# A change to a kernel

A Trainium2 kernel in Tile. Each change is traced through the code before it is run; then its result is given, and at the end why.

## The inputs

From the reference program:

~~~python
kernel_name = 'mk_conv_attn_hybrid_d2_conv_nhwc384_2615e8'
~~~

The reference program's inputs, by name, type and shape:

~~~text
x: float32 [4, 32, 32, 384]
L0_conv_w_q: float32 [384, 384]
L0_conv_b_q: float32 [384]
L0_conv_w_off0: float32 [3, 3, 64, 384]
L0_conv_b_off0: float32 [384]
L0_conv_ln_g: float32 [384]
L0_conv_ln_b: float32 [384]
L0_conv_w_offp: float32 [64, 2]
L0_conv_w_k: float32 [384, 384]
L0_conv_b_k: float32 [384]
L0_conv_w_v: float32 [384, 384]
L0_conv_b_v: float32 [384]
L0_conv_w_out: float32 [384, 384]
L0_conv_b_out: float32 [384]
L0_conv_rpe: float32 [63, 63, 6]
L1_attn_qkv_w: float32 [384, 1152]
L1_attn_qkv_b: float32 [1152]
L1_attn_proj_w: float32 [384, 384]
L1_attn_proj_b: float32 [384]
L1_attn_lambda_k1: float32 [12, 32]
L1_attn_lambda_v1: float32 [12, 32]
L1_attn_lambda_k2: float32 [12, 32]
L1_attn_lambda_v2: float32 [12, 32]
L1_ffn_gate_w: float32 [384, 4]
L1_ffn_gate_b: float32 [4]
L1_ffn_w1: float32 [4, 384, 1536]
L1_ffn_b1: float32 [4, 1536]
L1_ffn_w2: float32 [4, 1536, 384]
L1_ffn_b2: float32 [4, 384]
~~~

## The kernel

This version passes the check below. Parts that the changes do not touch are left out, as marked.

~~~python
import math
from contextlib import ExitStack
import numpy as np
import concourse.bass as bass
import concourse.tile as tile
from concourse import mybir
from concourse.masks import make_identity
from concourse._compat import with_exitstack
F32 = mybir.dt.float32
I32 = mybir.dt.int32
AF = mybir.ActivationFunctionType
ALU = mybir.AluOpType
AX = mybir.AxisListType
PSUM = bass.MemoryType.PSUM
DRAM = bass.MemoryType.DRAM
P = 128
B, HI, WI, NC = 4, 32, 32, 384
N = HI * WI
NB = N // P
CK = NC // P
G, GC = 6, 64
# ... lines 22 to 27 left out
WIN = 33
WROWS = 33
H1, D1 = 12, 32
E_N, HID = 4, 1536
# ... lines 32 to 35 left out
N_BLK = sum(p[2] for p in PHASES)
def bc(ap, axis, n):
    dims = [list(d) for d in ap.ap]
    dims.insert(axis, [0, n])
    return bass.AP(ap.tensor, ap.offset, dims)
# ... lines 41 to 49 left out
):
    nc = tc.nc
    ctx.enter_context(nc.allow_non_contiguous_dma(reason="images and small vectors"))
    dram = ctx.enter_context(tc.tile_pool(name="dram", bufs=1, space=DRAM))
    const = ctx.enter_context(tc.tile_pool(name="const", bufs=1))
    out_t = out.rearrange("b h w c -> b (h w) c")
    out_r = out.rearrange("b h w c -> (b h w) c")
    xs_in = x.rearrange("b h w c -> b (h w) c")
    ident = const.tile([P, P], F32, tag="ident", name="ident")
# ... lines 59 to 61 left out
    BK, BV, BQ, BO = CK, 2 * CK, 3 * CK, 4 * CK
    B1 = BO + G
    NROW = B1 + E_N * HC
    cols = const.tile([P, NROW], F32, tag="cols", name="cols")
    ab_ctx = ExitStack()
    ab = ab_ctx.enter_context(tc.tile_pool(name="ab", bufs=1, side="right"))
    bw = [ab.tile([P, NB, G, 4], F32, tag=f"bw{b}", name=f"bw{b}") for b in range(B)]
    widx = [ab.tile([P, NB, G], I32, tag=f"widx{b}", name=f"widx{b}") for b in range(B)]
    q_d = [dram.tile([CK, P, N], F32, tag=f"q_d{b}", name=f"q_d{b}") for b in range(B)]
    k_d = [dram.tile([CK, P, N], F32, tag=f"k_d{b}", name=f"k_d{b}") for b in range(B)]
    v_d = [dram.tile([N, NC], F32, tag=f"v_d{b}", name=f"v_d{b}") for b in range(B)]
    img = [dram.tile([G * NPIX, 2 * GC], F32, tag=f"img{b}", name=f"img{b}") for b in range(B)]
    x1_d = [dram.tile([N, NC], F32, tag=f"x1_d{b}", name=f"x1_d{b}") for b in range(B)]
# ... lines 75 to 92 left out
    with tc.tile_pool(name="a_w", bufs=1) as aw, tc.tile_pool(name="a_1", bufs=1) as a1, tc.tile_pool(
        name="a_2", bufs=2
    ) as a2, tc.tile_pool(name="a_s", bufs=2) as asm, tc.tile_pool(
        name="a_mm", bufs=4, space=PSUM
    ) as pmm, tc.tile_pool(name="a_tr", bufs=2, space=PSUM) as ptr, tc.tile_pool(
        name="a_st", bufs=2, space=PSUM
    ) as pst:
# ... lines 100 to 105 left out
        for at, src, n in (
            (0, b_q, CK),
            (BK, b_k, CK),
            (BV, b_v, CK),
            (BQ, qkv_b[0:NC], CK),
        ):
# ... lines 112 to 128 left out
        for g in range(G):
            r0 = (g % 2) * GC
# ... lines 131 to 215 left out
        def front(b):
            xt = xin[b]
            inv = 1.0 / (N * (NC // 32))
            def group_mean(src, name):
                ps = pst.tile([P, 512], F32, tag="st", name=f"ps_{name}")
                for k in range(NB):
                    r0 = 32 * (k % 4)
# ... lines 223 to 229 left out
                ps = pst.tile([P, 512], F32, tag="st", name=f"ps2_{name}")
# ... lines 231 to 243 left out
                t = a2.tile([P, NB // 2, NC], F32, tag="half", bufs=1, name=f"sq{b}_{f}")
# ... lines 245 to 247 left out
            va = group_mean(lambda k: sq[k // 4][:, k % 4, :], f"gvar{b}")
            r = rstd_of(asm, va, 1e-5, [P, 32], f"grstd{b}")
            nc.vector.tensor_tensor(by_group(xn), by_group(xn), of_group(r), ALU.mult)
            yield
            xnT = a1.tile([P, CK, N], F32, tag="T", name=f"xnT{b}")
            for k0 in range(0, NB, 4):
                transposed(xnT[:, :, k0 * P : (k0 + 4) * P], xn[:, k0 : k0 + 4, :], f"xn{b}_{k0}")
            yield
            qpad = a1.tile([P, CK, WP, WP], F32, tag="qpad", name=f"qpad{b}")
            nc.gpsimd.memset(qpad, 0.0)
            for c in range(CK):
                for f in range(2):
                    ps = pmm.tile([P, 512], F32, tag="mm", name=f"psq{b}_{c}_{f}")
                    for cc in range(CK):
                        nc.tensor.matmul(
                            ps,
# ... lines 264 to 268 left out
                    nc.scalar.activation(
                        qpad[:, c, 1 + 16 * f : 17 + 16 * f, 1 : WP - 1],
                        ps.rearrange("p (y x) -> p y x", x=WI),
                        AF.Identity,
                        bias=cols[:, c : c + 1],
                    )
                    qt = a2.tile([P, 512], F32, tag="kt", name=f"qt{b}_{c}_{f}")
                    nc.scalar.activation(qt, ps, AF.Identity, bias=cols[:, c : c + 1])
                    nc.sync.dma_start(q_d[b][c][:, f * 512 : (f + 1) * 512], qt)
                yield
            iv = image(b).rearrange("g y x e c -> y x e g c")
            for k in range(NB):
                for r4 in range(4):
                    for e in range(2):
                        nc.sync.dma_start(
                            iv[1 + 4 * k + r4 - e, 1 : WP - 1, e, :, :],
                            xn[32 * r4 : 32 * r4 + 32, k, :].rearrange("p (g c) -> p g c", c=GC),
                        )
            yield
            o = a1.tile([P, NB, NC], F32, tag="o", name=f"o{b}")
            oh = o.rearrange("p (f j) c -> p j f c", f=2)
            for c in range(CK):
                ps = [pmm.tile([P, 512], F32, tag="mm", name=f"pso{b}_{c}_{s}") for s in range(2)]
                for t in range(9):
                    dy, dx = divmod(t, 3)
                    for s in range(2):
                        half = slice(s * GC, (s + 1) * GC)
                        for f in range(2):
                            nc.tensor.matmul(
                                ps[s][f * GC : (f + 1) * GC, :],
                                wc[half, t, c, :],
                                qpad[half, c, 16 * f + dy : 16 * f + dy + 16, dx : dx + WI],
# ... lines 301 to 303 left out
                yield
                for s in range(2):
                    at = BO + 2 * c + s
                    oT = a2.tile([P, 512], F32, tag="oT", name=f"oT{b}_{c}_{s}")
                    nc.scalar.activation(oT, ps[s], AF.Identity, bias=cols[:, at : at + 1])
                    pt = ptr.tile([P, 512], F32, tag="tr", name=f"pt_o{b}_{c}_{s}")
                    for j in range(4):
                        nc.tensor.transpose(
                            pt[:, j * P : (j + 1) * P], oT[:, j * P : (j + 1) * P], ident
                        )
                    c0 = c * P + s * GC
                    nc.scalar.copy(
                        oh[:, :, :, c0 : c0 + GC], pt.rearrange("p (j f c) -> p j f c", j=4, f=2)
                    )
                yield
            mv = asm.tile([P, NB, 2], F32, tag="mv", name=f"omv{b}")
            for k in range(NB):
                st = asm.tile([P, 6], F32, tag="bn", name=f"obn{b}_{k}")
                nc.vector.bn_stats(st, o[:, k, :])
                nc.vector.bn_aggr(mv[:, k, :], st)
            normed[b] = o, mv
        def tail(b):
# ... lines 326 to 329 left out
            for k in range(NB):
                nc.scalar.activation(
                    o[:, k, :], o[:, k, :], AF.Identity, scale=r[:, k : k + 1], bias=mr[:, k : k + 1]
                )
            nc.vector.tensor_tensor(o, o, bc(lng[:, :], 1, NB), ALU.mult)
            nc.vector.tensor_tensor(o, o, bc(lnb[:, :], 1, NB), ALU.add)
            nc.scalar.activation(o, o, AF.Gelu)
            yield
            off = asm.tile([P, NB, G, 2], F32, tag="off", name=f"off{b}")
            for t in range(2):
                for f in range(2):
                    blocks = slice(4 * f, 4 * f + 4)
                    pr = a2.tile([P, NB // 2, NC], F32, tag="half", bufs=1, name=f"pr{b}_{t}_{f}")
                    nc.vector.tensor_tensor(
                        pr.rearrange("p k (g c) -> p (k g) c", c=GC),
                        o[:, blocks, :].rearrange("p k (g c) -> p (k g) c", c=GC),
                        bc(wp[:, :, t], 1, NB // 2 * G),
                        ALU.mult,
                    )
                    nc.vector.tensor_reduce(
                        off[:, blocks, :, t], pr.rearrange("p k (g c) -> p k g c", c=GC), AX.X, ALU.add
                    )
            yield
            nc.scalar.activation(off, off, AF.Tanh)
            pos = asm.tile([P, NB, G, 2], F32, tag="pos", name=f"pos{b}")
            nc.vector.tensor_scalar(pos, off, HI / 2.0, None, ALU.mult)
            nc.vector.tensor_tensor(pos, pos, bc(ref[:, :, :], 2, G), ALU.add)
# ... lines 357 to 364 left out
            nc.vector.tensor_scalar(w, pos, 0.5, None, ALU.add)
# ... lines 366 to 383 left out
            nc.vector.tensor_tensor(ad, ad, bc(base[:, 0, :], 1, NB), ALU.add)
# ... lines 385 to 387 left out
            nc.vector.tensor_scalar(s, pos, -1.0, 1.0, ALU.mult, ALU.add)
# ... lines 389 to 392 left out
            for t, at in ((1, 0), (0, 2)):
                nc.vector.tensor_scalar(bw[b][:, :, :, at], s[:, :, :, t], -1.0, 1.0, ALU.mult, ALU.add)
                nc.vector.tensor_copy(bw[b][:, :, :, at + 1], s[:, :, :, t])
# ... lines 396 to 398 left out
            nc.vector.tensor_tensor(ad, ad, bc(base[:, 1, :], 1, NB), ALU.add)
            nc.vector.tensor_copy(widx[b], ad)
            img_b = img[b][:, :]
            for f in range(2):
                xs = a2.tile([P, NB // 2, NC], F32, tag="xs", name=f"xs{b}_{f}")
                for k4 in range(4):
                    k = 4 * f + k4
                    ga = a2.tile([P, G, 2, 2 * GC], F32, tag="ga", name=f"ga{b}_{k}")
                    for g in range(G):
                        nc.gpsimd.indirect_dma_start(
# ... lines 409 to 411 left out
                            in_offset=bass.IndirectOffsetOnAxis(ap=pidx[:, k, g : g + 1], axis=0),
                        )
                    nc.vector.tensor_tensor(
                        ga.rearrange("p g s (e c) -> p (g s e) c", c=GC),
                        ga.rearrange("p g s (e c) -> p (g s e) c", c=GC),
                        bc(w4[:, k].rearrange("p g s e -> p (g s e)"), 2, GC),
                        ALU.mult,
                    )
                    d = a2.tile([P, G, 2 * GC], F32, tag="d", name=f"d{b}_{k}")
                    nc.vector.tensor_tensor(d, ga[:, :, 0, :], ga[:, :, 1, :], ALU.add)
                    xk = xs[:, k4, :].rearrange("p (g c) -> p g c", c=GC)
                    nc.vector.tensor_tensor(xk, d[:, :, :GC], d[:, :, GC:], ALU.add)
                    yield
                xsT = a2.tile([P, CK, 512], F32, tag="xsT", name=f"xsT{b}_{f}")
                transposed(xsT, xs, f"xs{b}_{f}")
                for c in range(CK):
                    ps = pmm.tile([P, 512], F32, tag="mm", name=f"psk{b}_{c}_{f}")
                    for cc in range(CK):
                        nc.tensor.matmul(
                            ps,
# ... lines 432 to 436 left out
                    kt = a2.tile([P, 512], F32, tag="kt", name=f"kt{b}_{c}_{f}")
                    nc.scalar.activation(
                        kt, ps, AF.Identity, scale=GC**-0.5, bias=cols[:, BK + c : BK + c + 1]
                    )
                    nc.sync.dma_start(k_d[b][c][:, f * 512 : (f + 1) * 512], kt)
                for k4 in range(4):
                    k = 4 * f + k4
                    ps = pmm.tile([P, 512], F32, tag="mm", name=f"psv{b}_{k}")
                    for cc in range(CK):
                        nc.tensor.matmul(
                            ps[:, :NC],
                            xsT[:, cc, k4 * P : (k4 + 1) * P],
                            wv[:, cc, :],
                            start=(cc == 0),
                            stop=(cc == CK - 1),
                        )
                    vt = a2.tile([P, NC], F32, tag="vt", name=f"vt{b}_{k}")
                    nc.scalar.copy(vt, ps[:, :NC])
                    nc.sync.dma_start(v_d[b][k * P : (k + 1) * P, :], vt)
                yield
        normed = {}
        for b in range(B + 1):
            ahead = front(b) if b < B else iter(())
            behind = tail(b - 1) if b > 0 else iter(())
            left = True
            while left:
                left = False
                for part in (ahead, ahead, behind):
                    left = next(part, part) is not part or left
    early_ctx = ExitStack()
    early = early_ctx.enter_context(tc.tile_pool(name="early", bufs=1))
    x0 = early.tile([P, NB, NC], F32, tag="x0", name="xr0")
    qkvw = early.tile([P, CK, 3 * NC], F32, tag="qkvw", name="qkvw")
    bkv = early.tile([P, 2 * NC], F32, tag="bkv", name="bkv")
    def load_early():
        nc.sync.dma_start(x0, x1_d[0].rearrange("(k p) c -> p k c", p=P))
        nc.sync.dma_start(qkvw, qkv_w.rearrange("(a p) d -> p a d", p=P))
# ... lines 474 to 480 stand in the diff
    ) as by, tc.tile_pool(name="b_ps", bufs=1, space=PSUM) as bps:
        wo = bwp.tile([P, CK, NC], F32, tag="wo", name="wo")
        nc.scalar.dma_start(wo, w_out.rearrange("(a p) d -> p a d", p=P))
        bo = bwp.tile([P, NC], F32, tag="bo", name="bo")
        row_bcast(bo, b_out)
        va = []
        for par in range(2):
            t = bwp.tile([P, NB, P], F32, tag=f"va{par}", name=f"va{par}")
            r0 = (1 - par) * GC
            nc.gpsimd.memset(t[:, :, r0 : r0 + GC], 1.0)
            va.append(t)
        table_ap = table[:, :]
# ... lines 493 to 499 stand in the diff
            nc.sync.dma_start(
# ... lines 501 to 522 stand in the diff
                        out_offset=None,
# ... lines 524 to 703 stand in the diff
    for b in range(1, B):
        t = xpool.tile([P, NB, NC], F32, tag=f"x{b}", name=f"xr{b}")
        xb.append(t)
    cw = early_ctx.enter_context(tc.tile_pool(name="c_w", bufs=1))
    projw = cw.tile([P, CK, NC], F32, tag="projw", name="projw")
    nc.sync.dma_start(projw, proj_w.rearrange("(a p) d -> p a d", p=P))
    bproj = cw.tile([P, NC], F32, tag="bproj", name="bproj")
    nc.sync.dma_start(bproj, bc(proj_b, 0, P))
    gm = cw.tile([P, CK, P], F32, tag="gm", name="gm")
    nc.sync.dma_start(gm, bc(c_gauss, 1, CK))
    lam = []
    for n, (lk, lv) in enumerate(((lam_k1, lam_v1), (lam_k2, lam_v2))):
        lt = []
        for src in (lk, lv):
            t = cw.tile([P, CK, D1], F32, tag=f"lam{len(lt)}", name=f"lam{n}_{len(lt)}")
            for c in range(CK):
                nc.sync.dma_start(t[:, c, :], bc(src[4 * c : 4 * c + 4, :], 1, D1))
            lt.append(t)
        nc.vector.tensor_tensor(lt[0], lt[0], lt[1], ALU.mult)
        s = cw.tile([P, CK], F32, tag=f"lams{n}", name=f"lams{n}")
        nc.vector.tensor_reduce(s, lt[0], AX.X, ALU.add)
        nc.scalar.activation(s, s, AF.Exp)
        lam.append(s)
    lf = cw.tile([P, CK], F32, tag="lf", name="lf")
    nc.vector.tensor_tensor(lf, lam[0], lam[1], ALU.subtract)
    lam_init = 0.8 - 0.6 * math.exp(-0.3 * (2 - 1))
    nc.vector.tensor_scalar(lf, lf, lam_init, None, ALU.add)
    nc.vector.tensor_scalar(lf, lf, -1.0, 1.0, ALU.mult, ALU.add)
    nc.vector.tensor_tensor(gm, gm, bc(lf[:, :], 2, P), ALU.mult)
    for b in range(1, B):
        nc.sync.dma_start(xb[b], x1_d[b].rearrange("(k p) c -> p k c", p=P))
    dw0 = ctx.enter_context(tc.tile_pool(name="d_w0", bufs=1, side="right"))
    ds0 = ctx.enter_context(tc.tile_pool(name="d_s0", bufs=1, side="right"))
    rt = ctx.enter_context(tc.tile_pool(name="rt", bufs=1, side="right"))
    tri = rt.tile([P, P], F32, tag="tri", name="tri")
    nc.gpsimd.affine_select(
        tri, ones, pattern=[[1, P]], compare_op=ALU.is_gt, fill=0.0, base=0, channel_multiplier=-1
# ... lines 741 to 748 left out
    for b in range(B):
        for s_ in range(2):
            for j in range(2):
                nc.vector.tensor_scalar(ent[b][:, :, s_, j], tok, float(b * N), None, ALU.add)
            nc.vector.memset(ent[b][:, :, s_, 3], 0.0)
    run = rt.tile([P, E_N], F32, tag="run", name="run")
    at = rt.tile([P, E_N], F32, tag="at", name="at")
    for e in range(E_N):
        nc.gpsimd.memset(run[:, e : e + 1], float(e * CAP))
        nc.gpsimd.memset(at[:, e : e + 1], float(e * CAP))
# ... lines 759 to 763 left out
    def apart(group, i_, reason):
        tc.declare_no_dep(i_.ins, group=group, reason=reason)
        tc.add_to_no_dep_group(group, i_.ins)
    blocks = [(b, size) for b, size, n in PHASES for _ in range(n)]
    SP = [mybir.EngineType.SP]
    def fetch(i, pool, small):
        b, size = blocks[i]
        why = "the table is made of clipped counts"
        e = nc.values_load(
            btab[0:1, i, 0:1], engines=SP, min_val=0, max_val=E_N - 1,
            skip_runtime_bounds_check_because=why,
        )
        r = nc.values_load(
            btab[0:1, i, 1:2], engines=SP, min_val=0, max_val=ROWS - size,
# ... lines 778 to 780 left out
        nc.sync.dma_start(
            en[:, : size // P, :], tab_d[bass.DynSlice(r, size), :].rearrange("(p k) c -> p k c", p=P)
# ... lines 783 to 786 left out
        for k in range(size // P):
            nc.gpsimd.indirect_dma_start(
                out=xr[:, k, :],
                out_offset=None,
                in_=tn_d[: (b + 1) * N, :],
                in_offset=bass.IndirectOffsetOnAxis(ap=ei[:, k, 0:1], axis=0),
            )
        t1 = pool.tile([P, CK, HID], F32, tag="w1", name=f"w1_{i}")
        nc.sync.dma_start(
            t1, w1[bass.DynSlice(e, 1)].rearrange("o (a p) d -> p (o a) d", p=P)
        )
        t2 = pool.tile([P, HC, NC], F32, tag="w2", name=f"w2_{i}")
        nc.sync.dma_start(
            t2, w2[bass.DynSlice(e, 1)].rearrange("o (a p) d -> p (o a) d", p=P)
        )
        c1_ = small.tile([P, HC], F32, tag="b1c", name=f"b1c{i}")
        nc.sync.dma_start(c1_, b1_d[bass.DynSlice(e, 1)].rearrange("o p a -> (o p) a"))
        r2 = small.tile([P, NC], F32, tag="b2r", name=f"b2r{i}")
        nc.sync.dma_start(r2, bc(b2[bass.DynSlice(e, 1)].rearrange("o c -> (o c)"), 0, P))
        return dict(size=size, en=en, ei=ei, xr=xr, w1=t1, w2=t2, b1=c1_, b2=r2)
    def turn(d, i, pool, dtr):
        d["xT"] = xT = pool.tile([P, CK, 512], F32, tag="dxT", name=f"d_xT{i}")
        for c in range(CK):
            pt = dtr.tile([P, 512], F32, tag="tr", name=f"e_tr{i}_{c}")
            for k in range(d["size"] // P):
                nc.tensor.transpose(
                    pt[:, k * P : (k + 1) * P], d["xr"][:, k, c * P : (c + 1) * P], ident
                )
            nc.vector.tensor_copy(xT[:, c, : d["size"]], pt[:, : d["size"]])
    def layer_norm(pool, small, b, name):
        mv = small.tile([P, NB, 2], F32, tag="mv", name=f"{name}mv{b}")
        for k in range(NB):
            st = small.tile([P, 6], F32, tag="bn", name=f"{name}bn{b}_{k}")
            nc.vector.bn_stats(st, xb[b][:, k, :])
            nc.vector.bn_aggr(mv[:, k, :], st)
        r = rstd_of(small, mv[:, :, 1], 1e-5, [P, NB], f"{name}r{b}")
        for k in range(NB):
# ... lines 824 to 827 left out
            yield k, t
    with tc.tile_pool(name="c_1", bufs=1) as c1, tc.tile_pool(name="c_2", bufs=2) as c2, tc.tile_pool(
        name="c_s", bufs=2
    ) as cs, tc.tile_pool(name="c_tr", bufs=2, space=PSUM) as ctr, tc.tile_pool(
        name="c_mm", bufs=4, space=PSUM
    ) as cmm, tc.tile_pool(name="c_a", bufs=1, space=PSUM) as ca, tc.tile_pool(
        name="c_g", bufs=1, space=PSUM
    ) as cg:
        def gate(b):
# ... lines 837 to 840 left out
            for k in range(NB):
                st = cs.tile([P, 6], F32, tag="bn", name=f"d_lnbn{b}_{k}")
                nc.vector.bn_stats(st, xb[b][:, k, :])
                nc.vector.bn_aggr(mv[:, k, :], st)
            r = rstd_of(cs, mv[:, :, 1], 1e-5, [P, NB], f"d_lnr{b}")
            for k in range(NB):
# ... lines 847 to 850 left out
                for c in range(CK):
                    nc.tensor.transpose(pt[:, c, :], tn[:, k, c * P : (c + 1) * P], ident)
                tT = c2.tile([P, CK, P], F32, tag="tT", name=f"d_tT{b}_{k}")
                nc.scalar.copy(tT, pt)
# ... lines 855 to 858 left out
                yield
            nc.sync.dma_start(tn_d[b * N : (b + 1) * N, :].rearrange("(k p) c -> p k c", p=P), tn)
            sc = cs.tile([P, NB, E_N], F32, tag="sc", name=f"sc{b}")
            nc.vector.tensor_tensor(sc, pg[:, 0], bc(gb[:, :], 1, NB), ALU.add)
            mx = cs.tile([P, NB], F32, tag="mx", name=f"mx{b}")
            nc.vector.tensor_reduce(mx, sc, AX.X, ALU.max)
            nc.vector.tensor_tensor(sc, sc, bc(mx[:, :], 2, E_N), ALU.subtract)
            nc.scalar.activation(sc, sc, AF.Exp)
            nc.vector.tensor_reduce(mx, sc, AX.X, ALU.add)
            nc.vector.reciprocal(mx, mx)
            nc.vector.tensor_tensor(sc, sc, bc(mx[:, :], 2, E_N), ALU.mult)
            cnt = cs.tile([P, NB, E_N], F32, tag="cnt", name=f"cnt{b}")
            gt = cs.tile([P, NB], F32, tag="gt", name=f"gt{b}")
            for e in range(E_N):
                first = True
                for j in range(E_N):
                    if j == e:
                        continue
                    dst = cnt[:, :, e] if first else gt
# ... lines 878 to 880 left out
                    if not first:
                        nc.vector.tensor_tensor(cnt[:, :, e], cnt[:, :, e], gt, ALU.add)
                    first = False
            yield
            nc.vector.tensor_scalar(cnt, cnt, 1.5, None, ALU.is_lt)
            nc.vector.tensor_tensor(sc, sc, cnt, ALU.mult)
            nc.vector.tensor_reduce(mx, sc, AX.X, ALU.add)
            nc.vector.tensor_scalar(mx, mx, 1e-9, None, ALU.add)
            nc.vector.reciprocal(mx, mx)
            nc.vector.tensor_tensor(sc, sc, bc(mx[:, :], 2, E_N), ALU.mult)
            yield
# ... lines 892 to 899 left out
            yield
# ... lines 901 to 908 left out
            for s_ in range(2):
# ... lines 910 to 912 left out
                nc.vector.tensor_reduce(sl, t, AX.X, ALU.add)
                si = cs.tile([P, NB], I32, tag=f"si{s_}", name=f"si{b}_{s_}")
                nc.vector.tensor_copy(si, sl)
                slots.append(si)
                t = cs.tile([P, NB, E_N], F32, tag="selt", name=f"selw{b}_{s_}")
                nc.vector.tensor_tensor(t, sel[:, s_], sc, ALU.mult)
                nc.vector.tensor_reduce(ent[b][:, :, s_, 2], t, AX.X, ALU.add)
            yield
            for k in range(NB):
                for s_ in range(2):
                    i_ = nc.gpsimd.indirect_dma_start(
                        out=tab_d[:, :],
                        out_offset=bass.IndirectOffsetOnAxis(ap=slots[s_][:, k : k + 1], axis=0),
# ... lines 926 to 931 left out
            for ph, size, n in PHASES:
                if ph == b:
                    last = i0 + n == N_BLK
# ... lines 935 to 980 left out
        def lin(b):
# ... lines 982 to 990 left out
            for k in range(NB):
                kv = c2.tile([P, 2 * NC], F32, tag="kv", name=f"kv{b}_{k}")
                for n in range(2):
                    ps = cmm.tile([P, 512], F32, tag="mm", name=f"c_kv{b}_{k}_{n}")
# ... lines 995 to 1011 left out
            for c in range(CK):
                for f in range(2):
                    ps = cmm.tile([P, 512], F32, tag="mm", name=f"c_q{b}_{c}_{f}")
# ... lines 1015 to 1044 left out
            for c in range(CK):
                for f in range(2):
                    ps = cmm.tile([P, 512], F32, tag="mm", name=f"c_o{b}_{c}_{f}")
# ... lines 1048 to 1052 left out
            for k in range(NB):
                ps = cmm.tile([P, 512], F32, tag="mm", name=f"c_y{b}_{k}")
# ... lines 1055 to 1065 left out
        def drain(*parts):
            left = True
            while left:
                left = False
                for part in parts:
                    left = next(part, part) is not part or left
        for b in range(B + 1):
# ... lines 1073 to 1077 left out
            if b == 1:
                first = fetch(0, dw0, ds0)
    early_ctx.close()
    with tc.tile_pool(name="d_w1", bufs=1) as dw1, tc.tile_pool(name="d_s1", bufs=1) as ds1, tc.tile_pool(
        name="d_2", bufs=2
    ) as d2p, tc.tile_pool(
        name="d_h", bufs=3
    ) as dh, tc.tile_pool(
        name="d_ph", bufs=2, space=PSUM
    ) as dph, tc.tile_pool(name="d_tr", bufs=2, space=PSUM) as dtr, tc.tile_pool(
        name="d_acc", bufs=1, space=PSUM
    ) as dacc:
# ... lines 1090 to 1106 left out
        for i in range(N_BLK):
# ... lines 1108 to 1145 left out
            for s_ in range(nk):
# ... lines 1147 to 1149 left out
                i_ = nc.gpsimd.indirect_dma_start(
# ... lines 1151 to 1175 left out
        for row, weight in ((k, 0.5 if odd else 1.0), (k + 1, 0.5 if odd else 0.0)):
# ... lines 1177 to 1184 left out
def kernel(**inputs):
# ... lines 1186 to 1190 left out
    for name, value in given.items():
        a = np.ascontiguousarray(value)
        arrays[f"in_{name}"] = a
        args.append(
            nc.dram_tensor(f"in_{name}", a.shape, mybir.dt.from_np(a.dtype), kind="ExternalInput").ap()
        )
    args.append(nc.dram_tensor("out_0", (B, HI, WI, NC), F32, kind="ExternalOutput").ap())
# ... lines 1198 to 1201 left out
~~~

## The check

Each version is built for the chip and then run in the instruction-level simulator with its race detector on. The run must end, and the outputs must be finite and agree with the reference within bounds. A version can fail by a data race, a semaphore race, a deadlock, NaN or inf, wrong values, a read of memory that it has not written, or a refusal by the build. The simulator fills memory that was never written with NaN and refuses most reads of bytes that still belong to an earlier tile. Tile gives a tile its slot at its first write; tiles of one tag take their slots in the order in which the code first writes them, while other ready work may be reordered; a deadlock over slots is found when the kernel is built. The race detector takes semaphore waits and drains, with what follows from them, as order. Queue order serves between TensorE's matmuls and transposes, except in the row-tile case below; on another engine it does not order a compute instruction's write after an earlier compute instruction's read, whatever the distance. It also counts as data races, when nothing orders them, two engines on one PSUM bank and 32-partition quadrant, reads included; two matmuls from different row tiles of one tiling mode into one bank and quadrant; and two Pool instructions in which different Q7 cores both read or both write the same 16 partitions, the cores being counted from each operand's start partition. A wait on an engine's compute instruction covers its earlier compute instructions. Most reads of SBUF or PSUM bytes last written under another tensor's name are refused, padding included.

## Change 1, to the kernel above

~~~diff
--- before.py
+++ after.py
@@ -474,7 +474,7 @@
         nc.sync.dma_start(bkv, bc(qkv_b[NC : 3 * NC], 0, P))
     with tc.tile_pool(name="b_w", bufs=1) as bwp, tc.tile_pool(name="b_qkv", bufs=2) as bq, tc.tile_pool(
         name="b_win", bufs=4
-    ) as bwin, tc.tile_pool(name="b_t", bufs=3) as bt, tc.tile_pool(name="b_o", bufs=3) as bo_, tc.tile_pool(
+    ) as bwin, tc.tile_pool(name="b_t", bufs=4) as bt, tc.tile_pool(name="b_o", bufs=4) as bo_, tc.tile_pool(
         name="b_s", bufs=6
     ) as bS, tc.tile_pool(name="b_m", bufs=2) as bm, tc.tile_pool(name="b_ao", bufs=1) as bao, tc.tile_pool(
         name="b_y", bufs=3
@@ -493,7 +493,23 @@
         units = [(b, h) for b in range(B) for h in range(G)]
         ao = {}
         heads = {}
-        ready = {}
+        HALF = [slice(e * GC, (e + 1) * GC) for e in range(2)]
+        FULL = [slice(f * 512, (f + 1) * 512) for f in range(2)]
+        SYNC = mybir.DependencyInfo(mybir.DependencyClass.Sync, mybir.DependencyReason.DATA)
+        token = bwp.tile([P, 2], F32, tag="token", name="token")
+        nc.vector.memset(token, 0.0)
+        KP = NB // 2
+        NP = KP * len(units)
+        def load_qk(u):
+            b, h = u
+            c, r0 = h // 2, (h % 2) * GC
+            q = bq.tile([P, N], F32, tag="q", name=f"q{b}_{h}")
+            k = bq.tile([P, NB, GC], F32, tag="k", name=f"k{b}_{h}")
+            ks = k_d[b][c][r0 : r0 + GC, :].rearrange("p (a e j) -> p a e j", e=2, j=GC)
+            for e in range(2):
+                nc.sync.dma_start(q[HALF[e], :], q_d[b][c][r0 : r0 + GC, :])
+                nc.sync.dma_start(k[HALF[e]], ks[:, :, 1 - e, :])
+            return q, k
         def load_v(u):
             b, h = u
             r0 = (h % 2) * GC
@@ -501,22 +517,13 @@
                 va[h % 2][:, :, r0 : r0 + GC],
                 v_d[b][:, h * GC : (h + 1) * GC].rearrange("(k p) c -> p k c", p=P),
             )
-        def lerp(u):
-            b, h = u
-            c, r0 = h // 2, (h % 2) * GC
-            q = bq.tile([P, N], F32, tag="q", name=f"q{b}_{h}")
-            k = bq.tile([P, NB // 2, P], F32, tag="k", name=f"k{b}_{h}")
-            ks = k_d[b][c][r0 : r0 + GC, :].rearrange("p (a e j) -> p a e j", e=2, j=P)
-            for e in range(2):
-                half = slice(e * GC, (e + 1) * GC)
-                nc.sync.dma_start(q[half, :], q_d[b][c][r0 : r0 + GC, :])
-                nc.sync.dma_start(k[half], ks[:, :, e, :])
-            S = []
-            m = None
-            for kp in range(NB // 2):
-                ts, os_ = [], []
+        wins, ts, os_, pss, Ss, turns = {}, {}, {}, {}, {}, {}
+        qk, ms, nms, pbss, pos, avs = {}, {}, {}, {}, {}, {}
+        def fetch_windows(p):
+            if p < NP:
+                b, h = units[p // KP]
                 for e in range(2):
-                    nb = 2 * kp + e
+                    nb = 2 * (p % KP) + e
                     win = bwin.tile([P, WROWS * WIN], F32, tag="win", name=f"win{b}_{h}_{nb}")
                     nc.gpsimd.indirect_dma_start(
                         out=win,
@@ -524,180 +531,285 @@
                         in_=table_ap,
                         in_offset=bass.IndirectOffsetOnAxis(ap=widx[b][:, nb, h : h + 1], axis=0),
                     )
-                    wt = [bw[b][:, nb, h, i : i + 1] for i in range(4)]
-                    t = bt.tile([P, HI, WIN], F32, tag="t", name=f"t{b}_{h}_{nb}")
-                    tf = t.rearrange("p y x -> p (y x)")
-                    nc.scalar.activation(tf, win[:, : HI * WIN], AF.Copy, scale=wt[0])
-                    nc.vector.scalar_tensor_tensor(tf, win[:, WIN:], wt[1], tf, ALU.mult, ALU.add)
-                    o = bo_.tile([P, HI, WI], F32, tag="o", name=f"o{b}_{h}_{nb}")
-                    nc.scalar.activation(o, t[:, :, 0:WI], AF.Copy, scale=wt[2])
-                    ts.append(t)
-                    os_.append(o.rearrange("p y x -> p (y x)"))
-                ps = [
-                    bps.tile([P, N], F32, tag=f"s{e}", name=f"ps{b}_{h}_{2 * kp + e}") for e in range(2)
-                ]
-                for f in range(2):
-                    cols_ = slice(f * 512, (f + 1) * 512)
-                    for e in range(2):
-                        half = slice(e * GC, (e + 1) * GC)
-                        nc.tensor.matmul(
-                            ps[e][:, cols_], k[half, kp, :], q[half, cols_], start=True, stop=False
-                        )
-                for e in range(2):
-                    for f in range(2):
-                        cols_ = slice(f * 512, (f + 1) * 512)
-                        nc.tensor.matmul(ps[e][:, cols_], ident, os_[e][:, cols_], start=False, stop=True)
-                st = bS.tile([P, 2, N], F32, tag="S", name=f"S{b}_{h}_{kp}")
+                    wins[p, e] = win
+        def weight(p, e, i):
+            b, h = units[p // KP]
+            return bw[b][:, 2 * (p % KP) + e, h, i : i + 1]
+        def upper(p, e):
+            if p < NP:
+                t = bt.tile([P, HI, WIN], F32, tag="t", name=f"t{p}_{e}")
+                nc.scalar.activation(
+                    t.rearrange("p y x -> p (y x)"), wins[p, e][:, : HI * WIN], AF.Copy,
+                    scale=weight(p, e, 0),
+                )
+                ts[p, e] = t
+        def lower(p, e):
+            if p < NP:
+                tf = ts[p, e].rearrange("p y x -> p (y x)")
+                nc.vector.scalar_tensor_tensor(
+                    tf, wins.pop((p, e))[:, WIN:], weight(p, e, 1), tf, ALU.mult, ALU.add
+                )
+        def left(p, e):
+            if p < NP:
+                o = bo_.tile([P, HI, WI], F32, tag="o", name=f"o{p}_{e}")
+                nc.scalar.activation(o, ts[p, e][:, :, 0:WI], AF.Copy, scale=weight(p, e, 2))
+                os_[p, e] = o.rearrange("p y x -> p (y x)")
+        def scores(p, step):
+            if p >= NP:
+                return
+            i, kp = divmod(p, KP)
+            if step == 0:
+                if kp == 0:
+                    qk[i] = load_qk(units[i])
+                pss[p] = bps.tile([P, 2, N], F32, tag="s", name=f"ps{p}")
+            q, k = qk[i]
+            ps = pss[p]
+            e, d = 1 - step, step
+            made = []
+            for f in range(2):
+                for r in range(2):
+                    made.append(nc.tensor.matmul(
+                        ps[HALF[1 - r], e, FULL[f]], k[HALF[r], 2 * kp + e, :], q[HALF[r], FULL[f]],
+                        start=(step == 0), stop=(step == 1),
+                    ))
+                for r in range(2):
+                    made.append(nc.tensor.matmul(
+                        ps[HALF[r], d, FULL[f]], ident[HALF[r], HALF[r]], os_[p, d][HALF[r], FULL[f]],
+                        start=(step == 0), stop=(step == 1),
+                    ))
+            if step == 0:
+                turns[p] = made
+            else:
+                for i_ in made:
+                    tc.add_manual_dep(i_.ins, turns[p].ins.name, SYNC, reason="second quarters")
+                del turns[p]
+        def turn_over(p):
+            if p < NP:
+                i_ = nc.scalar.copy(token[:, 1:2], token[:, 0:1])
+                for j_ in turns[p]:
+                    tc.add_manual_dep(i_.ins, j_.ins.name, SYNC, reason="first quarters")
+                turns[p] = i_
+        def right(p):
+            if p < NP:
+                ps = pss.pop(p)
+                st = bS.tile([P, 2, N], F32, tag="S", name=f"S{p}")
                 for e in range(2):
                     nc.vector.scalar_tensor_tensor(
                         st[:, e, :].rearrange("p (y x) -> p y x", x=WI),
-                        ts[e][:, :, 1:WIN],
-                        bw[b][:, 2 * kp + e, h, 3:4],
-                        ps[e].rearrange("p (y x) -> p y x", x=WI),
+                        ts.pop((p, e))[:, :, 1:WIN],
+                        weight(p, e, 3),
+                        ps[:, e, :].rearrange("p (y x) -> p y x", x=WI),
                         ALU.mult,
                         ALU.add,
                     )
-                S.append(st)
+                    del os_[p, e]
+                Ss[p] = st
+        def running(p):
+            if p < NP:
+                i, kp = divmod(p, KP)
                 if kp == 1:
-                    m = bm.tile([P, 2, N], F32, tag="m", name=f"m{b}_{h}")
-                    nc.vector.tensor_tensor(m, S[0], S[1], ALU.max)
-                elif kp > 1:
-                    nc.vector.tensor_tensor(m, m, S[kp], ALU.max)
-                if kp == NB // 2 - 1:
-                    nc.vector.tensor_tensor(m[:, 0, :], m[:, 0, :], m[:, 1, :], ALU.max)
-                    ready[u] = S, m
-                yield
-        def spread(ps, col):
-            for j in range(NB):
-                a = col[:, j : j + 1]
+                    ms[i] = bm.tile([P, 2, N], F32, tag="m", bufs=1, name=f"m{i}")
+                if kp:
+                    nc.vector.tensor_tensor(ms[i], Ss[p - 1] if kp == 1 else ms[i], Ss[p], ALU.max)
+                if kp == KP - 1:
+                    nc.vector.tensor_tensor(ms[i][:, 0, :], ms[i][:, 0, :], ms[i][:, 1, :], ALU.max)
+        def highest(i, part):
+            if i >= len(units):
+                return
+            if part == 0:
+                pm = bps.tile([P, NB, P], F32, tag="x", name=f"pm{i}")
+                m = ms.pop(i)
+                for j in range(NB):
+                    nc.tensor.transpose(pm[:, j, :], m[:, 0, j * P : (j + 1) * P], ident)
+                nms[i] = pm
+            else:
+                nm = bm.tile([P, NB], F32, tag="nm", name=f"nm{i}")
+                nc.vector.tensor_reduce(nm, nms[i], AX.X, ALU.max, negate=True)
+                nms[i] = nm
+        def spread(i, part):
+            if i >= len(units):
+                return
+            if part == 0:
+                col = nms.pop(i)
+                pb = bps.tile([P, N], F32, tag="x", name=f"pb{i}")
+                for j in range(NB):
+                    a = col[:, j : j + 1]
+                    nc.tensor.matmul(
+                        pb[:, j * P : (j + 1) * P],
+                        bass.AP(a.tensor, a.offset, [list(a.ap[0]), [0, P]]),
+                        ident,
+                        start=True,
+                        stop=True,
+                    )
+                pbss[i] = pb
+            else:
+                pbs = bm.tile([P, N], F32, tag="pbs", bufs=1, name=f"pbs{i}")
+                nc.scalar.copy(pbs, pbss[i])
+                pbss[i] = pbs
+        def minus(p):
+            if 0 <= p < NP:
+                nc.vector.tensor_tensor(Ss[p], Ss[p], bc(pbss[p // KP][:, :], 1, 2), ALU.add)
+        def weights_of(p):
+            if 0 <= p < NP:
+                nc.scalar.activation(Ss[p], Ss[p], AF.Exp)
+        def values(p, f):
+            if not 0 <= p < NP:
+                return
+            i, kp = divmod(p, KP)
+            h = units[i][1]
+            if kp == 0 and f == 0:
+                pos[i] = [bps.tile([P, 512], F32, tag=f"o{g}", name=f"po{i}_{g}") for g in range(2)]
+            for e in range(2):
                 nc.tensor.matmul(
-                    ps[:, j * P : (j + 1) * P],
-                    bass.AP(a.tensor, a.offset, [list(a.ap[0]), [0, P]]),
-                    ident,
-                    start=True,
-                    stop=True,
+                    pos[i][f],
+                    va[h % 2][:, 2 * kp + e, :],
+                    Ss[p][:, e, FULL[f]],
+                    start=(kp == 0 and e == 0),
+                    stop=(kp == KP - 1 and e == 1),
                 )
-        def highest(u):
-            b, h = u
-            m = ready[u][1]
-            pm = bps.tile([P, NB, P], F32, tag="x", name=f"pm{b}_{h}")
-            for j in range(NB):
-                nc.tensor.transpose(pm[:, j, :], m[:, 0, j * P : (j + 1) * P], ident)
-            nm = bm.tile([P, NB], F32, tag="nm", name=f"nm{b}_{h}")
-            nc.vector.tensor_reduce(nm, pm, AX.X, ALU.max, negate=True)
-            return nm
-        later = []
-        def one_later():
-            if later:
-                later.pop(0)()
-        def soft(u, nm):
-            b, h = u
-            S, _ = ready.pop(u)
-            pb = bps.tile([P, N], F32, tag="x", name=f"pb{b}_{h}")
-            spread(pb, nm)
-            pbs = bm.tile([P, N], F32, tag="pbs", bufs=1, name=f"pbs{b}_{h}")
-            nc.scalar.copy(pbs, pb)
-            yield
-            po = [bps.tile([P, 512], F32, tag=f"o{f}", name=f"po{b}_{h}_{f}") for f in range(2)]
-            for kp in range(NB // 2):
-                nc.vector.tensor_tensor(S[kp], S[kp], bc((pbs if kp else pb)[:, :], 1, 2), ALU.add)
-                nc.scalar.activation(S[kp], S[kp], AF.Exp)
-                for e in range(2):
-                    for f in range(2):
-                        nc.tensor.matmul(
-                            po[f],
-                            va[h % 2][:, 2 * kp + e, :],
-                            S[kp][:, e, f * 512 : (f + 1) * 512],
-                            start=(kp == 0 and e == 0),
-                            stop=(kp == NB // 2 - 1 and e == 1),
-                        )
-                if kp == NB // 2 - 1:
-                    av = by.tile([P, N], F32, tag="av", bufs=2, name=f"av{b}_{h}")
-                    for f in range(2):
-                        nc.scalar.copy(av[:, f * 512 : (f + 1) * 512], po[f])
-                    outputs(u, av)
-                yield
-        def outputs(u, av):
-            b, h = u
+            if f == 1:
+                del Ss[p]
+        def out_of(p):
+            i, kp = divmod(p, KP)
+            if 0 <= p < NP and kp == KP - 1:
+                avs[i] = av = by.tile([P, N], F32, tag="av", bufs=1, name=f"av{i}")
+                for f in range(2):
+                    nc.scalar.copy(av[:, FULL[f]], pos[i][f])
+                del pos[i]
+                if i + 2 < len(units):
+                    load_v(units[i + 2])
+        state = {}
+        def to_queries(i, part):
+            if not 0 <= i < len(units):
+                return
+            b, h = units[i]
             r0 = (h % 2) * GC
-            def scaled():
-                pr = bps.tile([P, NB, P], F32, tag="x", name=f"pr{b}_{h}")
+            if part == 0:
+                pr = bps.tile([P, NB, P], F32, tag="x", name=f"pr{i}")
+                av = avs.pop(i)
                 for j in range(NB):
                     nc.tensor.transpose(pr[:, j, :], av[:, j * P : (j + 1) * P], ident)
-                ri = bm.tile([P, NB], F32, tag="ri", name=f"ri{b}_{h}")
+                state["pr"] = pr
+            else:
+                pr = state.pop("pr")
+                ri = bm.tile([P, NB], F32, tag="ri", name=f"ri{i}")
                 nc.vector.reciprocal(ri, pr[:, :, GC - r0])
                 if h % 2 == 0:
                     heads[b] = bao.tile([P, NB, P], F32, tag="at", name=f"at{b}_{h}")
                 nc.vector.tensor_tensor(
                     heads[b][:, :, r0 : r0 + GC], pr[:, :, r0 : r0 + GC], bc(ri[:, :], 2, GC), ALU.mult
                 )
-            def turned():
+        waiting = []
+        def to_channels(i, part):
+            if not 0 <= i < len(units) or units[i][1] % 2 == 0:
+                return
+            b, h = units[i]
+            if part == 0:
+                pi = bps.tile([P, N], F32, tag="x", name=f"pi{i}")
+                for j in range(NB):
+                    nc.tensor.transpose(pi[:, j * P : (j + 1) * P], heads[b][:, j, :], ident)
+                state["pi"] = pi
+            else:
                 if h == 1:
-                    ao[b] = bao.tile([P, CK, N], F32, tag="ao", name=f"ao{b}")
-                at = heads[b]
-                pi = bps.tile([P, N], F32, tag="x", name=f"pi{b}_{h}")
-                for j in range(NB):
-                    nc.tensor.transpose(pi[:, j * P : (j + 1) * P], at[:, j, :], ident)
+                    ao[b] = bao.tile([P, CK, N], F32, tag="ao", bufs=2, name=f"ao{b}")
                 at_ = BV + h // 2
                 nc.scalar.activation(
-                    ao[b][:, h // 2, :], pi, AF.Identity, bias=cols[:, at_ : at_ + 1]
+                    ao[b][:, h // 2, :], state.pop("pi"), AF.Identity, bias=cols[:, at_ : at_ + 1]
                 )
-            def projected(j):
-                py = bps.tile([P, 2, 512], F32, tag="x", name=f"y{b}_{j}")
-                rows_ = slice(2 * j * P, (2 * j + 2) * P)
-                xk = by.tile([P, 2, NC], F32, tag="xk", bufs=2, name=f"xk{b}_{j}")
-                nc.sync.dma_start(xk, xs_in[b, rows_, :].rearrange("(k p) c -> p k c", p=P))
-                nc.gpsimd.tensor_tensor(xk, xk, bc(bo[:, :], 1, 2), ALU.add)
-                for i in range(2):
-                    k = 2 * j + i
-                    for c in range(CK):
-                        nc.tensor.matmul(
-                            py[:, i, :NC],
-                            ao[b][:, c, k * P : (k + 1) * P],
-                            wo[:, c, :],
-                            start=(c == 0),
-                            stop=(c == CK - 1),
-                        )
-                nc.vector.tensor_tensor(xk, py[:, :, :NC], xk, ALU.add)
-                nc.sync.dma_start(x1_d[b][rows_, :].rearrange("(k p) c -> p k c", p=P), xk)
-            later.append(scaled)
-            if h % 2:
-                later.append(turned)
-            if h == G - 1:
-                for j in range(NB // 2):
-                    later.append(lambda j=j: projected(j))
-        load_v(units[0])
-        load_v(units[1])
-        gens = {}
-        def scores(i):
-            if i < len(units):
-                if i not in gens:
-                    gens[i] = lerp(units[i])
-                next(gens[i], None)
-        for _ in range(NB // 2):
-            scores(0)
-        scores(1)
-        nm = highest(units[0])
-        for i, u in enumerate(units):
-            part = soft(u, nm)
-            next(part)
-            scores(i + 1)
-            for kp in range(NB // 2 - 1):
-                next(part)
-                one_later()
-                if kp < 2:
-                    scores(i + 1)
-                    one_later()
-            if i + 1 < len(units):
-                scores(i + 2)
-                nm = highest(units[i + 1])
-            next(part)
-            if i + 2 < len(units):
-                load_v(units[i + 2])
-            if i == 2 * G:
-                load_early()
-        while later:
-            one_later()
+                if h == G - 1:
+                    waiting.extend((b, k) for k in range(NB))
+        def project(part):
+            if part == 0:
+                if not waiting:
+                    return
+                b, k = waiting.pop(0)
+                xk = by.tile([P, NC], F32, tag="xk", bufs=3, name=f"xk{b}_{k}")
+                nc.sync.dma_start(xk, xs_in[b, k * P : (k + 1) * P, :])
+                nc.gpsimd.tensor_tensor(xk, xk, bo, ALU.add)
+                py = bps.tile([P, 512], F32, tag="x", name=f"y{b}_{k}")
+                for c in range(CK):
+                    nc.tensor.matmul(
+                        py[:, :NC],
+                        ao[b][:, c, k * P : (k + 1) * P],
+                        wo[:, c, :],
+                        start=(c == 0),
+                        stop=(c == CK - 1),
+                    )
+                state["y"] = b, k, xk, py
+            elif "y" in state:
+                b, k, xk, py = state.pop("y")
+                nc.vector.tensor_tensor(xk, py[:, :NC], xk, ALU.add)
+                nc.sync.dma_start(x1_d[b][k * P : (k + 1) * P, :], xk)
+        with tc.manual_schedule(
+            engines={mybir.EngineType.PE, mybir.EngineType.Activation, mybir.EngineType.DVE}
+        ):
+            load_v(units[0])
+            load_v(units[1])
+            for p in range(2):
+                fetch_windows(p)
+            for p in range(2):
+                for e in range(2):
+                    upper(p, e)
+                    lower(p, e)
+                    left(p, e)
+                fetch_windows(p + 2)
+            scores(0, 0)
+            turn_over(0)
+            scores(0, 1)
+            right(0)
+            for g in range(NP + 6):
+                i, kp = divmod(g, KP)
+                first, last = kp == 0, kp == KP - 1
+                values(g - 5, 0)
+                for e in range(2):
+                    upper(g + 2, e)
+                scores(g + 1, 0)
+                turn_over(g + 1)
+                if first:
+                    minus(g - 4)
+                    scores(g + 1, 1)
+                    values(g - 5, 1)
+                    for e in range(2):
+                        lower(g + 2, e)
+                        left(g + 2, e)
+                    out_of(g - 5)
+                    weights_of(g - 4)
+                    project(0)
+                else:
+                    running(g)
+                    if kp == 2:
+                        to_queries(i - 2, 1)
+                    else:
+                        project(1)
+                    values(g - 5, 1)
+                    if kp == 2:
+                        to_channels(i - 2, 0)
+                    for e in range(2):
+                        lower(g + 2, e)
+                        left(g + 2, e)
+                    if kp == 2:
+                        to_channels(i - 2, 1)
+                    if last:
+                        highest(i, 0)
+                        highest(i, 1)
+                    scores(g + 1, 1)
+                    minus(g - 4)
+                    weights_of(g - 4)
+                    if last:
+                        spread(i, 0)
+                        spread(i, 1)
+                    elif kp == 1:
+                        to_queries(i - 2, 0)
+                    else:
+                        project(0)
+                fetch_windows(g + 4)
+                right(g + 1)
+                if g == 2 * G * KP:
+                    load_early()
+            project(1)
+            while waiting:
+                project(0)
+                project(1)
     ab_ctx.close()
     xpool = early_ctx.enter_context(tc.tile_pool(name="x", bufs=1))
     xb = [x0]
~~~

### Trace

1. Diff, in order.
   - Pools: `b_t` and `b_o` go from 3 to 4 buffers.
   - New constants: `HALF`, `FULL`, `SYNC`, `token`, `KP = NB // 2`, `NP = KP * len(units)`.
   - `load_qk`: `k` becomes `[P, NB, GC]`, with halves loaded from `ks[:, :, 1 - e, :]`.
   - `lerp`, `soft`, `outputs` and the `later` list are replaced by `fetch_windows`, `upper`, `lower`, `left`, `scores`, `turn_over`, `right`, `running`, `highest`, `spread`, `minus`, `weights_of`, `values`, `out_of`, `to_queries`, `to_channels` and `project`.
   - PSUM tags: `s0` and `s1` become one `s` of `[P, 2, N]`; `x`, `o0` and `o1` stay.
   - SBUF tags: `m` and `av` get `bufs=1`, `ao` gets 2, `xk` becomes three of `[P, NC]`.
   - A `manual_schedule` block runs `for g in range(NP + 6)`, then a tail that empties `waiting`.

2. PSUM space. `s` is 2*1024*4 = 8192 bytes, 4 banks; `x` is 4096 bytes, 2 banks; `o0` and `o1` take one each. The sum is 8 of 8 banks.

3. Is the quarter-array score arithmetic right? `k[HALF[r]]` holds keys of sub-block `1 - r`, and the output is `ps[HALF[1 - r], e, FULL[f]]`, so key and partition agree. The contraction is over the 64 channels in both operands' `HALF[r]`. The bias term is `ident[HALF[r], HALF[r]]` into `ps[HALF[r], d, ...]`. Step 0 has e=1, d=0; step 1 has e=0, d=1, so each bank gets both terms once.

4. Do different row tiles meet in one bank and quadrant? In step 0, bank (0,f) gets row r into half r and bank (1,f) gets row r into half 1-r, which are distinct quadrants. Step 1 swaps the row tile for each quadrant. The Trainium skill's PSUM page says that such writes from different row tiles must be synchronized by software. `turn_over` makes a ScalarE copy depend on every step-0 matmul, and `tc.add_manual_dep(i_.ins, turns[p].ins.name, SYNC, ...)` makes each step-1 matmul depend on that copy. With the edges read as written, the pair is ordered.

5. Accumulation bits: a step-0 `start=True` clears one bank over the two quadrants it writes, and only one step-0 matmul touches them. Step 1 then adds where the bits are set. The PSUM page's zero-region rule gives the right sum here.

6. Slots, with middle trip g=8.
   - `win`: pairs 10 and 11 are held; `lower(10, e)` frees two before `fetch_windows(12)`. Four suffice.
   - `t`: pair 9 is live and pair 8 ended in `right(8)`, so `upper(10, e)` has two slots.
   - `o`: pair 9 holds two and pair 10 takes two.
   - `S`: after `values(3, 1)` pairs 4 to 8 are live; `right(9)` takes the sixth.

7. Can tag `x`, with one slot, lock? At kp=0 `project(0)` fills it and kp=1 `project(1)` empties it. Then `to_queries(i - 2, 0)` fills it and kp=2 `to_queries(i - 2, 1)` empties it; `to_channels` fills and empties; `project(0)` fills. At kp=3 `project(1)` empties it, then `highest` and `spread` each fill and empty. No first write precedes the previous tile's last read in program order.

8. The `o` tags: `out_of` runs at kp=0 for pair g-5, whose own kp is 3; `values` opens the next pair of tiles one trip later. `pbs` is rewritten in `spread(i, 1)`, placed after the last `minus` of unit i-1. `m` is freed by `highest(i, 0)` before the next unit's `running` at kp=1.

9. `load_early` at g=48: batch 0's last unit is 5, so `to_channels(5, 1)` runs with i=7, kp=2, g=30. Eight projections start at g=30, 32, ..., 44, and the last store is issued at g=45. `x1_d[0]` is therefore written before it is read.

10. Last trips. N=1024 gives NB=8, KP=4; 4*6 units give 24, so NP=96. `range(NP + 6)` runs g from 0 to 101.
    - g=100: i=25, kp=0. `values(95, 1)` finishes unit 23, and `out_of(95)` writes `avs[23]`.
    - g=101: i=25, kp=1. `elif kp == 1: to_queries(i - 2, 0)` transposes unit 23 into `pr`.
    - g=102 would have kp=2, where `to_queries(23, 1)`, `to_channels(23, 0)` and `to_channels(23, 1)` stand. The loop never reaches it.

11. Does the tail make up for it? It is `project(1)`, then `while waiting: project(0); project(1)`. None of these calls `to_queries` or `to_channels`. Unit 23 is b=3, h=5, and the only place that fills `waiting` for a batch is `if h == G - 1: waiting.extend(...)` inside `to_channels(i, 1)`. For batch 3 it would need i=25, kp=2.

12. Is something else already in `waiting` for batch 3? Earlier calls of `to_channels` with b=3 have h=1 and h=3 only, which fail the `h == G - 1` test. So no `project` call ever takes `(3, k)`, and `nc.sync.dma_start(x1_d[b][k * P : (k + 1) * P, :], xk)` is never made with b=3.

13. Who reads `x1_d[3]`? The printed `for b in range(1, B): nc.sync.dma_start(xb[b], x1_d[b].rearrange(...))` reads the whole of it for b=3. In the old text the final `while later: one_later()` drained scaling, turning and projecting alike; that drain for the last unit has gone. The only store into `x1_d` shown is the one in `project`. Batch 3's attention output and residual thus never reach DRAM, and the load reads 1024 rows nobody wrote.

14. Remaining places. The SBUF total cannot be formed from the printed lines; the change in the block is about +4224 +4096 -4096 -8192 +12288 -1536 = 6784 bytes per partition. GpSimd's `tensor_tensor(xk, xk, bo)` touches SBUF only. `token` is memset before the copies read it.

15. Weighing: row-tile order, slots and accumulation hold up on the printed lines. The short loop is certain on every schedule: it stops one trip before unit 23's second half, and `x1_d[3]` is then read unwritten. NaN further on would only follow from that read. The forecast is a read of memory that was never written, met at the load of `xb[3]`.

Verdict before the run: it reads memory that it has not written, or goes out of bounds (chance of passing: 4 in 100).

### Result

The version produced NaN or inf.

~~~text
NonfiniteError: x1_d3_98 has 393216 nan elements, 100%
~~~

## Trying a fix

Steps 10 to 13 found it: the trip count drops the second half of unit 23, so `waiting` never gets batch 3. The message's `x1_d3` is `x1_d[3]`, and 393216 is 1024 * 384, the whole tile, hence 100%. The loop needs trip 102.

~~~diff
--- before.py
+++ after.py
@@ -758,5 +758,5 @@
             scores(0, 1)
             right(0)
-            for g in range(NP + 6):
+            for g in range(NP + 7):
                 i, kp = divmod(g, KP)
                 first, last = kp == 0, kp == KP - 1
~~~

Trip 102 has i=25 and kp=2, so `to_queries(23, 1)` and both parts of `to_channels(23, ...)` run, `waiting` gets eight blocks, one starts there and the tail finishes all eight. Tag `x` is emptied before each refill, and the calls for pairs past 95 return at their guards. No space is added. What remains is a race or wrong value that the NaN hid, in the row-tile ordering above all. Chance of passing: 82 in 100.

The patched version passed the check.

The run confirms the added trip: batch 3 is projected and stored, and the check found no second fault behind the NaN; the patched version was not run on a chip. The patch cures the fault. It adds no order between instructions and gives up no part of the change. The tail could be mended instead, by calling `to_queries(23, 1)` and both parts of `to_channels(23, ...)` before its `project(1)` (not run).

## Why change 1 failed

The rule comes from the code: every unit must pass every stage, in the loop or in the code after it, so the bound has to cover the latest stage that the tail does not run, here the one at `i - 2` and kp=2. Before the change, `for i, u in enumerate(units)` took each unit through `soft` in its own turn, and no trip count had to cover a lag. A chip would be harmed too, since no instruction stores batch 3 and whatever lies in HBM would be used (not run).

The trace in hindsight. The fault that the trace found is the right one; the outcome was named as an unwritten read, while the check reported NaN. Steps 10 to 13 decide it.

Step 15 misjudges the kind of report: it leaves NaN to what comes after the read, while the message finds NaN in `x1_d3` itself, because the simulator fills memory that was never written with NaN. Step 12 is loose where it says the earlier batch 3 calls of `to_channels` "have h=1 and h=3 only": calls with h=0, 2 and 4 are made too, and return at the even-h test, so its conclusion stands.

Step 4 takes the direction of `add_manual_dep` as written; the patched version keeps those edges and passed, so under the check that reading stands.

To carry over. When a kernel is rewritten as a hand-skewed pipeline over one trip counter, run the last unit through every stage, and check that the loop bound, or the code after the loop, reaches the latest one, including the stage that fills a drain list.
